# A change to a kernel

A Trainium2 kernel in Tile for eight cores. Each change is traced through the code before it is run; then its result is given, and at the end why.

## The inputs

From the reference program:

~~~python
kernel_name = 'mk_vit_tower_cls_d1_tok_img512_r4_086c2f'
~~~

The reference program's inputs, by name, type and shape, before any split over the cores:

~~~text
x: bfloat16 [64, 2, 104, 104]
cls_tok: bfloat16 [1, 1, 128]
L0_tok_gamma: bfloat16 [10, 104, 104]
L0_tok_beta: bfloat16 [10, 104, 104]
L0_tok_W: bfloat16 [128, 10, 8, 8]
L0_tok_b: bfloat16 [128]
L0_attn_Wq: bfloat16 [128, 128]
L0_attn_Wk: bfloat16 [128, 128]
L0_attn_Wv: bfloat16 [128, 128]
L0_attn_memory0: bfloat16 [128, 128]
L0_ffn_W: bfloat16 [7, 160, 160]
L0_ffn_b: bfloat16 [7, 160]
~~~

## The kernel

This version passes the check below. Lines that stand in the diff are not repeated here, as marked.

~~~python
from concourse import mybir
import concourse.bass as bass
import concourse.tile as tile
import numpy as np
import ml_dtypes
from concourse.replica_groups import logical_to_physical_core_id, CoreAddress, get_dma_mask_from_physical
BF = mybir.dt.bfloat16
F32 = mybir.dt.float32
AL = mybir.AluOpType
AF = mybir.ActivationFunctionType
G = [list(range(8))]
# ... lines 12 to 18 stand in the diff
    return {}
def _consts():
    bf = ml_dtypes.bfloat16
    ca = np.zeros((128, 288), dtype=bf)
    for p in range(128):
        ca[p, p] = 1
    for s in range(2):
        for b in range(64):
            ca[64 * s + b, 128 + 2 * b + s] = 1
    for g in range(5):
# ... lines 29 to 35 stand in the diff
                cb[q * 4 + k * 2 + s, (2 * q + s) * 64:(2 * q + s) * 64 + 64] = 1
    for p in range(128):
        cb[p, 512 + p % 64] = 1
        cb[p, 512 + 64 + p % 64] = 1
    cen = np.eye(128) - 1.0 / 128
    cb[:, 640:768] = cen.astype(bf)
    for b in range(64):
        cb[b, 768 + b] = 1
    cb[:, 832] = 1.0 / 128
    for q in range(4):
# ... lines 46 to 51 stand in the diff
        sr = min(2 * r, 11)
        for s in range(2):
            row = sr + s
            ok = (r <= 5) or (r == 6 and s == 1)
            for half in range(2):
                w = 1.0 if (row == 0 and half == 0) or (row == 12 and half == 1) else 2.0
                ct[r, 64 * s:64 * s + 64, half] = (1 + 2 * w) if ok else 0
                ct[r, 64 * s:64 * s + 64, 2 + half] = -w if ok else 0
            ct[r, 64 * s:64 * s + 64, 4] = 0.0 if ok else 1e30
            for c in range(2):
                for i in range(8):
                    for j in range(8):
                        px = c * 64 + i * 8 + j
                        for g in range(1, 5):
                            down = g >= 3
                            right = g in (2, 4)
                            if down and row == 0 and i < 4:
                                gm[r, px, g, :, s] = 0
                            if (not down) and row == 12 and i >= 4:
                                gm[r, px, g, :, s] = 0
                            if (not right) and j < 4:
                                gm[r, px, g, 0, s] = 0
                            if right and j >= 4:
                                gm[r, px, g, 12, s] = 0
    ct[:, :, 6:136] = gm.reshape(8, 128, 130)
    cm = np.zeros((128, 15, 128), dtype=bf)
    for k in range(7):
        for p in range(128):
            cm[p, k, p] = 1
    return ca, cb, ct, cm
def kernel(tc, ins, outs):
    nc = tc.nc
    out = outs[0]
    V, S, P, T = nc.vector, nc.scalar, nc.gpsimd, nc.tensor
    ET = mybir.EngineType
    ca_np, cb_np, ct_np, cm_np = _consts()
    cad = nc.inline_tensor(ca_np, name="cad")
    cbd = nc.inline_tensor(cb_np, name="cbd")
    ctd = nc.inline_tensor(ct_np, name="ctd")
    cmd = nc.inline_tensor(cm_np.reshape(128, -1), name="cmd")
    with tc.sbuf_pool(name="sbuf", bufs=1) as pool, tc.psum_pool(name="pa", bufs=3) as ppa, tc.psum_pool(name="pb", bufs=3) as ppb, tc.psum_pool(name="pm", bufs=2) as pm:
        def sb(shape, dt, name):
            return pool.tile(shape, dt, name=name)
        def A(shape, dt, name):
            return ppa.tile(shape, dt, name=name, tag="a")
        def B(shape, dt, name):
            return ppb.tile(shape, dt, name=name, tag="b")
        def M(shape, dt, name):
# ... lines 100 to 110 stand in the diff
        W3 = sb([128, 4, 128], BF, "W3")
        brow = sb([1, 128], BF, "brow")
        ccol = sb([128, 1], BF, "ccol")
        crow = sb([64, 128], BF, "crow")
        wsq = sb([1, 2], F32, "wsq")
        sta = sb([128, 8, 2], F32, "sta")
        Sall = sb([128, 8, 128], BF, "Sall")
# ... lines 118 to 158 stand in the diff
            selc = [ca[0:20, 256:266], ca[0:20, 266:276]]
            mk = cb[0:16, 0:512].rearrange("p (q b) -> p q b", b=64)
            cen = cb[:, 640:768]
# ... lines 162 to 179 stand in the diff
            gps = []
            def gtrans(k):
                g = M([128, 13, 10], F32, f"gps{k}")
                for j in range(13):
                    for c in range(2):
                        T.matmul(g[64 * c:64 * c + 64, j], gmx[k][:, j], selc[c], start=True, stop=True)
                gps.append(g)
            gtm = sb([128, 5, 13, 2], BF, "gtm")
# ... lines 188 to 220 stand in the diff
                n = b - a
                pe = al([128, n, 64, 2], BF, f"pe{h}")
                p0 = al([128, n + 1, 64, 2], BF, f"p0{h}")
                p1 = al([128, n + 1, 64, 2], BF, f"p1{h}")
                for k in range(n):
                    T.matmul(pe[:, k], xp[:, a + k], perm, is_transpose=True)
                if h == 0:
                    gtrans(0)
                for k in range(n + 1):
                    T.matmul(p0[:, k], xq[0][:, a + k], perm, is_transpose=True)
                for k in range(n + 1):
                    T.matmul(p1[:, k], xq[1][:, a + k], perm, is_transpose=True)
                return [pe[:, 0:n], p1[:, 0:n], p1[:, 1:n + 1], p0[:, 0:n], p0[:, 1:n + 1]]
            def gam(h, srcs, g):
                a, b = HALF[h]
                V.tensor_tensor(gx[:, g, a:b], srcs[g], gtm[:, g, a:b].unsqueeze(2).broadcast_to([128, b - a, 64, 2]), AL.mult)
# ... lines 237 to 260 stand in the diff
            WX = sb([128, 2, 128], BF, "WX")
            MP = sb([128, 2, 128], BF, "MP")
            WvT = sb([128, 128], BF, "WvT")
            Y = sb([128, 2, 128], BF, "Y")
# ... lines 265 to 275 stand in the diff
                if cv[c] is None:
                    cv[c] = al([128, b - a, 128], F32, f"cv{c}")
# ... lines 278 to 291 stand in the diff
            T.matmul(mp2[:, 0], Y[:, 0], cen, start=True, stop=True)
            T.matmul(mp2[:, 1], cen, Y[:, 1], start=True, stop=True)
            T.matmul(mp2[:, 2], cen, WX[:, 1], start=True, stop=True)
            Y2 = sb([128, 128], BF, "Y2")
            McT, P0cT = MP[:, 0], MP[:, 1]
            S.copy(Y2[:], mp2[:, 0])
            S.copy(P0cT, mp2[:, 1])
            S.activation(WvT[:], mp2[:, 2], AF.Copy, scale=0.01)
# ... lines 300 to 307 stand in the diff
            sps = M([128, 128], F32, "sps")
# ... lines 309 to 320 stand in the diff
            V.tensor_scalar(dg[:, 0], d64, ms[:, 0:1], None, AL.mult)
            V.tensor_scalar(dg[:, 1], d64, ms[:, 1:2], None, AL.mult)
            for k in range(2):
# ... lines 324 to 329 stand in the diff
            V.tensor_tensor(St[:], mk, srow[:].unsqueeze(1).broadcast_to([16, 8, 64]), AL.mult)
            V.reciprocal(ms[:, 7:8], ms[:, 3:4])
            V.scalar_tensor_tensor(ms[:, 5:6], ms[:, 3:4], 1e-5, pf[:, 4:5], AL.mult, AL.add)
            epc = ms[:, 5:6]
            hX = sb([128, 13, 128], BF, "hX")
            Ux = sb([128, 13, 128], BF, "Ux")
            sq = sb([128, 13, 128], BF, "sq")
            ht = sb([128, 13, 128], BF, "ht")
            hz = sb([128, 13, 128], BF, "hz")
            vv = sb([128, 13, 128], BF, "vv")
            t1 = sb([128, 13], F32, "t1")
            t2 = sb([128, 13], F32, "t2")
            e2 = sb([128, 13], F32, "e2")
            vs = sb([128, 13], F32, "vs")
            rsd = sb([128, 13], F32, "rsd")
            zd = sb([128, 13], F32, "zd")
            Fb = sb([128, 3, 2, 128], BF, "Fb")
            St_b = sb([128, 128], BF, "St_b")
            T0b = sb([128, 128], BF, "T0b")
            def corr(c):
                n = CH[c][1] - CH[c][0]
                T.matmul(cv[c][:].rearrange("p j t -> p (j t)"), GB[:, c], St[:, 0:2 * n], start=False, stop=True)
            corr(0)
            corr(1)
            corr(2)
            conv(3, B, GO)
            corr(3)
            stp = B([128, 2, 13], F32, "stp")
            vp = [None] * 4
            tp = [None] * 2
            def tok(c):
                a, b = CH[c]
                for j in range(a, b):
                    T.matmul(tp[c // 2][:, j - CH[c // 2 * 2][0]], hX[:, j], ident, is_transpose=True)
                for j in range(a, b):
                    T.matmul(vp[c][:, j - a], hX[:, j], WvT[:], start=True, stop=True)
            def stats(c):
                a, b = CH[c]
                for j in range(a, b):
                    T.matmul(stp[:, 0, j:j + 1], hX[:, j], o128, start=True, stop=True)
                for j in range(a, b):
                    T.matmul(stp[:, 1, j:j + 1], sq[:, j], o128, start=True, stop=True)
            def chain(a, b):
                V.tensor_copy(t1[:, a:b], stp[:, 0, a:b])
                V.tensor_tensor(t1[:, a:b], t1[:, a:b], t1[:, a:b], AL.mult)
                V.scalar_tensor_tensor(t2[:, a:b], stp[:, 1, a:b], epc, t1[:, a:b], AL.add, AL.subtract)
                V.reciprocal(vs[:, a:b], t2[:, a:b])
            def vsc(c):
                a, b = CH[c]
                V.tensor_tensor(vv[:, a:b], vp[c][:], vs[:, a:b].unsqueeze(2).broadcast_to([128, b - a, 128]), AL.mult)
            def hte(eng, c):
                a, b = CH[c]
                q0 = CH[c // 2 * 2][0]
                (S.copy if eng is S else V.tensor_copy)(ht[:, a:b], tp[c // 2][:, a - q0:b - q0])
            def facc(c):
                a, b = CH[c]
                for j in range(a, b):
                    for s in range(2):
                        T.matmul(Fp[s][:], ht[64 * s:64 * s + 64, j], vv[64 * s:64 * s + 64, j], start=(j == 0), stop=(j == b - 1), skip_group_check=True)
            def uproj(c, al):
                a, b = CH[c]
                up = al([128, b - a, 128], F32, f"up{c}")
                T.matmul(up[:].rearrange("p j t -> p (j t)"), McT, hX[:, a:b].rearrange("p j t -> p (j t)"), start=True, stop=True)
                return up
            def hxe(eng, c):
                a, b = CH[c]
                (S.copy if eng is S else V.tensor_copy)(hX[:, a:b], cv[c][:])
            def sqe(eng, c):
                a, b = CH[c]
                if eng is S:
                    S.activation(sq[:, a:b], cv[c][:], AF.Square)
                else:
                    eng.tensor_tensor(sq[:, a:b], hX[:, a:b], hX[:, a:b], AL.mult)
            hxe(S, 0)
            hxe(V, 2)
            sqe(S, 0)
            tp[0] = A([128, 7, 128], BF, "tpA")
            vp[0] = A([128, 4, 128], F32, "vp0")
            hxe(S, 1)
            sqe(S, 1)
            tok(0)
            stats(0)
            hxe(V, 3)
            sqe(V, 2)
            sqe(V, 3)
            vp[1] = A([128, 3, 128], F32, "vp1")
            tok(1)
            stats(1)
            hte(S, 0)
            hte(S, 1)
            chain(0, 7)
            tp[1] = B([128, 6, 128], BF, "tpB")
            vp[2] = B([128, 4, 128], F32, "vp2")
            tok(2)
            stats(2)
            vsc(0)
            hte(S, 2)
            Fp = [M([128, 128], F32, f"Fp{s}") for s in range(2)]
            vp[3] = A([128, 2, 128], F32, "vp3")
            tok(3)
            stats(3)
            facc(0)
            vsc(1)
            chain(7, 13)
            hte(S, 3)
            S.copy(Fb[:, 0, 0], Fp[0][:])
            S.copy(Fb[:, 0, 1], Fp[1][:])
            facc(1)
            vsc(2)
            S.copy(Fb[:, 1, 0], Fp[0][:])
            S.copy(Fb[:, 1, 1], Fp[1][:])
            up0 = uproj(0, A)
            up1 = uproj(1, A)
            vsc(3)
            facc(2)
            S.copy(Fb[:, 2, 0], Fp[0][:])
            S.copy(Fb[:, 2, 1], Fp[1][:])
            facc(3)
            S.copy(T0b[:], Fp[0][:])
            V.tensor_tensor(St_b[:], Fp[1][:], T0b[:], AL.add)
            cc.remote_dma_broadcast_einops(Sall[:], St_b[:], remote_sem=sems[1], repeat="R p f -> S p R f")
            S.copy(Ux[:, 0:4], up0[:])
            V.tensor_copy(Ux[:, 4:7], up1[:])
            up2 = uproj(2, B)
            up3 = uproj(3, B)
            S.copy(Ux[:, 7:11], up2[:])
# ... lines 456 to 489 stand in the diff
            def scores(c, grp, eng):
                a, b = CH[c]
                n = b - a
                ncols = sum(n - jj for jj in grp) * 64
                scp = A([128, ncols], F32, f"scp{c}_{grp[0]}")
                scs = sb([128, ncols], BF, f"scs{c}_{grp[0]}")
                off = 0
                for jj in grp:
                    w = (n - jj) * 64
                    for s in range(2):
                        T.matmul(scp[64 * s:64 * s + 64, off:off + w], hX[:, a + jj, 64 * s:64 * s + 64], Ux[:, a + jj:b, 64 * s:64 * s + 64], start=True, stop=True)
                    for q in range(jj, n):
                        offm[(c, jj, q)] = (scs, off + 64 * (q - jj))
                    off += w
                (S.copy if eng is S else V.tensor_copy)(scs[:], scp[:])
            def base_(c, al):
                a, b = CH[c]
                n = b - a
                po = al([128, n, 128], F32, f"po{c}")
                pos[c] = po
                for j in range(n):
                    T.matmul(po[:, j], hX[:, a + j], P0cT, start=(j == 0), stop=False)
            def fbase(c):
                a, b = CH[c]
                for j in range(b - a):
                    for s in range(2):
                        T.matmul(pos[c][64 * s:64 * s + 64, j], Ux[:, a + j, 64 * s:64 * s + 64], Fb[:, c - 1, s], start=False, stop=False)
            def apply_(c):
                a, b = CH[c]
                for j in range(b - a):
                    for jj in range(j + 1):
                        scs, off = offm[(c, jj, j)]
                        for s in range(2):
                            T.matmul(pos[c][64 * s:64 * s + 64, j], scs[64 * s:64 * s + 64, off:off + 64], vv[64 * s:64 * s + 64, a + jj], start=False, stop=False)
            def resid(c):
                a, b = CH[c]
                T.matmul(pos[c][:].rearrange("p j t -> p (j t)"), ident, hz[:, a:b].rearrange("p j t -> p (j t)"), start=False, stop=False)
            scores(0, [0, 1], S)
            scores(0, [2, 3], V)
            scores(1, [0, 1, 2], S)
            base_(0, B)
            base_(1, B)
            base_(2, B)
            fbase(1)
            fbase(2)
            scores(2, [0, 1], V)
            scores(2, [2, 3], S)
# ... lines 537 to 550 stand in the diff
            def pfin(c):
                a, b = CH[c]
                for j in range(b - a):
                    for s in range(2):
                        T.matmul(pos[c][64 * s:64 * s + 64, j], Ux[:, a + j, 64 * s:64 * s + 64], Pb[:, s], start=False, stop=(j == b - a - 1))
            def bstat(c):
                a, b = CH[c]
                for j in range(b - a):
                    V.bn_stats(bn[:, a + j], pos[c][:, j])
            sm = sb([128, 13, 2], F32, "sm")
            def small(a, b):
                q = slice(a, b)
                V.tensor_tensor(sm[:, q], bn[:, q, 1:3], bn[:, q, 4:6], AL.add)
                V.tensor_tensor(f[:, 1, q], bn[:, q, 1], bn[:, q, 4], AL.subtract)
                V.tensor_tensor(f[:, 3, q], sm[:, q, 1], e2[:, q], AL.add)
                V.scalar_tensor_tensor(f[:, 1, q], f[:, 1, q], 32.0, f[:, 1, q], AL.mult, AL.mult)
                V.tensor_tensor(f[:, 3, q], f[:, 3, q], f[:, 1, q], AL.add)
                V.reciprocal(f[:, 3, q], f[:, 3, q])
                S.activation(f[:, 4, q], f[:, 3, q], AF.Sqrt, scale=128.0)
            def small2(a, b):
                q = slice(a, b)
                V.scalar_tensor_tensor(f[:, 5, q], sm[:, q, 0], -0.5, f[:, 4, q], AL.mult, AL.mult)
                V.tensor_tensor(f[:, 4, q], f[:, 4, q], rsd[:, q], AL.add)
            def fin(c, engs):
                a, b = CH[c]
                for j in range(b - a):
                    A_, B_ = f[:, 4, a + j:a + j + 1], f[:, 5, a + j:a + j + 1]
                    if engs[j] is S:
                        S.activation(o[:, a + j], pos[c][:, j], AF.Identity, bias=B_, scale=A_)
                    else:
                        V.tensor_scalar(o[:, a + j], pos[c][:, j], A_, B_, AL.mult, AL.add)
            resid(0)
            pfin(0)
            resid(1)
            pfin(1)
            bstat(0)
            small(0, 4)
            bstat(1)
            small2(0, 4)
            fin(0, [S, S, S, V])
            small(4, 7)
            base_(3, A)
            fbase(3)
            apply_(2)
            apply_(3)
            resid(2)
            pfin(2)
            resid(3)
            pfin(3)
            bstat(2)
            small2(4, 7)
            fin(1, [S, S, V])
            bstat(3)
            small(7, 13)
            small2(7, 13)
            fin(2, [S, V, S, V])
            fin(3, [S, V])
            cp2 = M([64, 128], F32, "cp2")
            T.matmul(cp2[:], cls[:], P0cT, start=True, stop=False)
            T.matmul(cp2[:], ucl[:], scl[:], start=False, stop=True)
            V.scalar_tensor_tensor(h2c[:], cp2[:], cst[:, 7:8], crow[:], AL.mult, AL.add, accum_out=ch[:, 0:1])
            S.activation(cjk[:], h2c[:], AF.Square, accum_out=ch[:, 1:2])
            V.tensor_scalar(ch[:, 0:2], ch[:, 0:2], 1.0 / 128, None, AL.mult)
            V.tensor_tensor(ch[:, 2:3], ch[:, 0:1], ch[:, 0:1], AL.mult)
            V.scalar_tensor_tensor(ch[:, 1:2], ch[:, 1:2], 1e-5, ch[:, 2:3], AL.add, AL.subtract)
            V.reciprocal(ch[:, 1:2], ch[:, 1:2])
            S.activation(ch[:, 2:3], ch[:, 1:2], AF.Sqrt)
            V.scalar_tensor_tensor(ch[:, 3:4], ch[:, 0:1], -1.0, ch[:, 2:3], AL.mult, AL.mult)
# ... lines 619 to 625 stand in the diff
                if me == 0:
                    cc.wait_entry_barrier(synchronizes=[oa[:]])
                    def store(eng, src, r, a, b):
                        if r == 6:
                            eng.dma_start(out=outv[:, 157 + a:157 + b, :], in_=src[64:128, a:b])
                            return
# ... lines 632 to 641 stand in the diff
                            for r in rs:
                                m = get_dma_mask_from_physical(logical_to_physical_core_id(base + r, 0), tgt)
# ... lines 644 to 650 stand in the diff
                    pa = CoreAddress.from_physical(tgt)
                    mask = get_dma_mask_from_physical(myp, tgt)
                    for k, (a, b) in enumerate(PIECES):
                        cc.remote_dma(oa[:, me, a:b], o[:, a:b], remote_sem=sems[2 + 2 * k + far], pid=pa.pnc, routing_id=pa.rid, dma_engine_mask=mask)
~~~

## The check

Each version is built for the chip and then run in the instruction-level simulator with its race detector on. The run must end, and the outputs must be finite and agree with the reference within bounds. A version can fail by a data race, a semaphore race, a deadlock, NaN or inf, wrong values, a read of memory that it has not written, or a refusal by the build. The simulator fills memory that was never written with NaN and refuses most reads of bytes that still belong to an earlier tile. Tile gives a tile its slot at its first write; tiles of one tag take their slots in the order in which the code first writes them, while other ready work may be reordered; a deadlock over slots is found when the kernel is built.

## Change 1, to the kernel above

~~~diff
--- before.py
+++ after.py
@@ -12,7 +12,7 @@
 AX = mybir.AxisListType.X
 CH = [(0, 4), (4, 7), (7, 11), (11, 13)]
 HALF = [(0, 7), (7, 13)]
-PIECES = [(0, 4), (4, 7), (7, 13)]
+PIECES = [(0, 7), (7, 13)]
 GO = [0, 3, 4, 1, 2]
 NPIX = 10.0 * 104 * 104
 def input_shard_spec():
@@ -29,7 +29,7 @@
         for c in range(2):
             for s in range(2):
                 ca[g * 4 + c * 2 + s, 256 + c * 10 + g * 2 + s] = 1
-    cb = np.zeros((128, 896), dtype=bf)
+    cb = np.zeros((128, 976), dtype=bf)
     for q in range(4):
         for k in range(2):
             for s in range(2):
@@ -46,6 +46,19 @@
         for s in range(2):
             cb[:, 836 + q * 4 + s] = -1
             cb[:, 852 + q * 4 + 2 + s] = 1
+    for q in range(16):
+        for sx in range(2):
+            cb[0, 896 + q * 4 + 2 + sx] = 1
+    for c in range(2):
+        for i in range(8):
+            for j in range(8):
+                px = c * 64 + i * 8 + j
+                h = 0 if i < 4 else 1
+                cb[px, 960 + h] = 1
+                if j < 4:
+                    cb[px, 960 + 4 + 2 + h] = 1
+                else:
+                    cb[px, 960 + 8 + 2 + h] = 1
     ct = np.zeros((8, 128, 136), dtype=bf)
     gm = np.ones((8, 128, 5, 13, 2), dtype=bf)
     for r in range(8):
@@ -100,11 +113,12 @@
             return pm.tile(shape, dt, name=name, tag="m")
         x = ins["x"][:, :, :, :].rearrange("b c i j -> b c (i j)")
         gb_in = [ins[n][:, :, :].rearrange("g i j -> g (i j)") for n in ("L0_tok_gamma", "L0_tok_beta")]
-        xs = sb([128, 8 + 3328 + 8], BF, "xs")
-        xm = xs[:, 8:8 + 3328].rearrange("p (c f) -> p c f", c=2)
+        xs = [sb([128, 8 + 1664 + 8], BF, f"xs{c}") for c in range(2)]
+        xm = [t[:, 8:8 + 1664] for t in xs]
+        wz = sb([128, 512], BF, "wz")
         gmr = [sb([20, 832], BF, f"gmr{k}") for k in range(2)]
         ca = sb([128, 288], BF, "ca")
-        cb = sb([128, 896], BF, "cb")
+        cb = sb([128, 976], BF, "cb")
         ct = sb([128, 136], BF, "ct")
         mi = sb([128, 8, 128], BF, "mi")
         W = sb([128, 640], BF, "W")
@@ -118,41 +132,49 @@
         oa = sb([128, 8, 13, 128], BF, "oa")
         o = sb([128, 13, 128], BF, "o")
         GX = {ET.PE, ET.Activation, ET.DVE, ET.Pool}
-        S.dma_start(out=ca[:], in_=cad[:])
-        for arm in tc.SwitchCoreId([ET.SP], n=128):
+        def img(c, off, n):
+            v = x[:, c, 0:n]
+            return bass.AP(v.tensor, v.offset + off, [list(v.ap[0]), [1, n]])
+        for arm in tc.SwitchCoreId([ET.SP, ET.Activation], n=128):
             r = arm.logical % 8
             r0 = min(2 * r, 11) * 832
             D = nc.sync.dma_start
+            S.dma_start(out=gmr[0][:], in_=gb_in[0][:, r0:r0 + 1664].rearrange("g (s f) -> g s f", s=2))
             if r == 0:
-                D(out=xm[0:64, :, 416:1664], in_=x[:, :, r0:r0 + 1248])
-                D(out=xm[64:128], in_=x[:, :, r0 + 416:r0 + 2080])
-                D(out=xm[0:64, :, 0:416], in_=x[:, :, 0:416])
-            elif r <= 5:
-                D(out=xm[0:64], in_=x[:, :, r0 - 416:r0 + 1248])
-                D(out=xm[64:128], in_=x[:, :, r0 + 416:r0 + 2080])
+                D(out=xm[0][0:64, 416:1664], in_=img(0, r0, 1248))
+                D(out=xm[0][0:64, 0:416], in_=img(0, 0, 416))
             else:
-                D(out=xm[0:64], in_=x[:, :, r0 - 416:r0 + 1248])
-                D(out=xm[64:128, :, 0:1248], in_=x[:, :, r0 + 416:r0 + 1664])
-                D(out=xm[64:128, :, 1248:1664], in_=x[:, :, 10400:10816])
-            D(out=gmr[0][:], in_=gb_in[0][:, r0:r0 + 1664].rearrange("g (s f) -> g s f", s=2))
+                D(out=xm[0][0:64], in_=img(0, r0 - 416, 1664))
+            D(out=xm[0][64:128], in_=img(0, r0 + 416, 1664))
+            D(out=xm[1][0:64], in_=img(1, r0 - 416, 1664))
+            if r >= 6:
+                D(out=xm[1][64:128, 0:1248], in_=img(1, r0 + 416, 1248))
+                D(out=xm[1][64:128, 1248:1664], in_=img(1, 10400, 416))
+            else:
+                D(out=xm[1][64:128], in_=img(1, r0 + 416, 1664))
             D(out=ct[:], in_=ctd[r])
             D(out=gmr[1][:], in_=gb_in[1][:, r0:r0 + 1664].rearrange("g (s f) -> g s f", s=2))
             D(out=mi[:].rearrange("p k f -> p (k f)"), in_=cmd[:, (7 - r) * 128:(7 - r) * 128 + 1024])
+        S.dma_start(out=ca[:], in_=cad[:])
         for i, n in enumerate(["L0_attn_Wq", "L0_attn_Wk", "L0_attn_Wv", "L0_attn_memory0"]):
             P.dma_start(out=W3[:, (0, 1, 3, 2)[i]], in_=ins[n][:, :])
         ncol = len(PIECES)
         with tc.collective(replica_groups=G, shared_outs=[sta[:], Sall[:], oa[:]], sems=2 + 2 * ncol) as cc, tc.manual_schedule(engines=GX):
             sems = cc.sems
-            S.dma_start(out=W[:], in_=ins["L0_tok_W"][:, :, :, :].rearrange("e c i j -> e (c i j)"))
-            S.dma_start(out=cb[:], in_=cbd[:])
-            P.dma_start(out=crow[:], in_=ins["cls_tok"][0, :, :].broadcast_to([64, 128]))
-            P.dma_start(out=ccol[:], in_=ins["cls_tok"][0, :, :].rearrange("o e -> e o"), allow_slow_non_contiguous=True)
-            P.dma_start(out=brow[:], in_=ins["L0_tok_b"][:].unsqueeze(0))
+            nc.sync.dma_start(out=W[:], in_=ins["L0_tok_W"][:, :, :, :].rearrange("e c i j -> e (c i j)"))
+            nc.sync.dma_start(out=cb[:], in_=cbd[:])
             gt = sb([128, 5, 16, 2, 2], BF, "gt")
+            P.memset(wz[:], 0.0)
             V.memset(wsq[:], 1.0)
-            V.memset(xs[:, 0:8], 0.0)
-            V.memset(xs[:, 3336:3344], 0.0)
+            eps7 = sb([128, 1], F32, "eps7")
+            V.memset(eps7[:], 1e-7)
+            for c in range(2):
+                V.memset(xs[c][:, 0:8], 0.0)
+                V.memset(xs[c][:, 1672:1680], 0.0)
             V.memset(gt[:], 0.0)
+            dum = M([128, 512], F32, "dum")
+            for k in range(9):
+                T.matmul(dum[:], wz[:, 0:128], wz[:], start=True, stop=True)
             S.activation(wsq[:, 1:2], wsq[:, 0:1], AF.Sqrt)
             ident = ca[:, 0:128]
             perm = ca[:, 128:256]
@@ -162,18 +184,19 @@
             d64 = cb[:, 768:832]
             o128 = cb[:, 832:833]
             selk = [cb[:, 836:852], cb[:, 852:868]]
+            krow = cb[0:1, 896:960]
+            wcol = cb[:, 960:972].rearrange("p (k f) -> p k f", k=3)
             pf = sb([128, 8], F32, "pf")
             cf = sb([128, 128], F32, "cf")
             xp = sb([128, 13, 128], BF, "xp")
             xq = [sb([128, 14, 128], BF, f"xq{a}") for a in range(2)]
-            def relay(eng, dst, w0, w1, row0, col0):
-                for c in range(2):
-                    n = w1 - w0
-                    base = 8 + c * 1664 + row0 * 104 + col0 + 8 * w0
-                    src = xs[:, base:base + 7 * 104 + 8 * n]
-                    src = bass.AP(src.tensor, src.offset, [list(src.ap[0]), [8, n], [104, 8], [1, 8]])
-                    d = dst[:, w0:w1, 64 * c:64 * c + 64].rearrange("p w (i j) -> p w i j", i=8)
-                    (S.copy if eng is S else eng.tensor_copy)(d, src)
+            def relay(eng, dst, w0, w1, row0, col0, c):
+                n = w1 - w0
+                base = 8 + row0 * 104 + col0 + 8 * w0
+                src = xs[c][:, base:base + 7 * 104 + 8 * n]
+                src = bass.AP(src.tensor, src.offset, [list(src.ap[0]), [8, n], [104, 8], [1, 8]])
+                d = dst[:, w0:w1, 64 * c:64 * c + 64].rearrange("p w (i j) -> p w i j", i=8)
+                (S.copy if eng is S else eng.tensor_copy)(d, src)
             gmx = [sb([20, 13, 64], BF, f"gmx{k}") for k in range(2)]
             def grelay(eng, k):
                 eng.tensor_copy(gmx[k][:].rearrange("p w (i j) -> p w i j", j=8), gmr[k][:].rearrange("p (i w j) -> p w i j", i=8, w=13))
@@ -188,33 +211,22 @@
             def gview(k):
                 return gps[k][:].rearrange("p j (g s) -> p g j s", s=2)
             st = sb([128, 2, 4], F32, "st")
-            junk = sb([128, 2, 416], BF, "junk")
-            junk2 = sb([128, 2, 416], BF, "junk2")
-            ej = sb([128, 4, 64], BF, "ej")
-            xh = [xm[:, :, 416 + 416 * h:832 + 416 * h] for h in range(2)]
-            def edge(h):
-                e = xh[h].rearrange("p c (i j) -> p (c i) j", j=104) if False else None
-                base = 8 + 416 + 416 * h
-                src = xs[:, base:base + 1664 + 416]
-                return bass.AP(src.tensor, src.offset, [list(src.ap[0]), [1664, 2], [104, 4], [100, 2], [1, 4]])
+            sqx = sb([128, 13, 128], BF, "sqx")
             (a0, b0), (a1, b1) = HALF
-            relay(V, xp, a0, b0, 4, 0)
-            grelay(V, 0)
-            relay(V, xq[0], a0, b0 + 1, 0, -4)
-            relay(V, xq[1], a0, b0 + 1, 8, -4)
-            for h in range(2):
-                S.activation(junk[:], xh[h], AF.Square, accum_out=st[:, 1, h:h + 1])
-            for h in range(2):
-                P.tensor_copy(ej[:, h].rearrange("p (c i e j) -> p c i e j", c=2, i=4, e=2), edge(h)) if False else None
-            for h in range(2):
-                V.tensor_scalar(junk2[:], xh[h], 1.0, None, AL.mult, AL.add, accum_out=st[:, 0, h:h + 1])
-            for h in range(2):
-                ev = ej[:, h].rearrange("p (c i e j) -> p c i e j", c=2, i=4, e=2)
-                S.activation(ev, edge(h), AF.Copy, accum_out=st[:, 0, 2 + h:3 + h])
-            for h in range(2):
-                S.activation(ej[:, 2 + h], ej[:, h], AF.Square, accum_out=st[:, 1, 2 + h:3 + h])
-            relay(S, xq[1], a1 + 1, b1 + 1, 8, -4)
-            relay(P, xq[0], a1 + 1, b1 + 1, 0, -4)
+            grelay(P, 0)
+            for c in range(2):
+                relay(V, xp, a0, b0, 4, 0, c)
+                relay(V, xp, a1, b1, 4, 0, c)
+                relay(V, xq[0], a0, b0 + 1, 0, -4, c)
+                relay(V, xq[1], a0, b0 + 1, 8, -4, c)
+                relay(P, xq[0], a1 + 1, b1 + 1, 0, -4, c)
+            relay(S, xq[1], a1 + 1, b1 + 1, 8, -4, 0)
+            S.activation(sqx[:, 0:7], xp[:, 0:7], AF.Square)
+            S.activation(sqx[:, 7:13], xp[:, 7:13], AF.Square)
+            relay(S, xq[1], a1 + 1, b1 + 1, 8, -4, 1)
+            P.dma_start(out=crow[:], in_=ins["cls_tok"][0, :, :].broadcast_to([64, 128]))
+            P.dma_start(out=ccol[:], in_=ins["cls_tok"][0, :, :].rearrange("o e -> e o"), allow_slow_non_contiguous=True)
+            P.dma_start(out=brow[:], in_=ins["L0_tok_b"][:].unsqueeze(0))
             gx = sb([128, 5, 13, 64, 2], BF, "gx")
             def trans(h, al):
                 a, b = HALF[h]
@@ -237,24 +249,35 @@
             s0 = trans(0, A)
             V.tensor_tensor(gtm[:], gview(0), ct[:, 6:136].rearrange("p (g j s) -> p g j s", g=5, s=2), AL.mult)
             gam(0, s0, GO[0])
+            V.tensor_copy(pf[:], ct[:, 0:8])
+            S.copy(gt[:, :, 0:13, 0, :], gview(0))
             gam(0, s0, GO[1])
-            V.tensor_copy(pf[:], ct[:, 0:8])
-            V.tensor_tensor(st[:], st[:], pf[:, 0:4].unsqueeze(1).broadcast_to([128, 2, 4]), AL.mult)
             gam(0, s0, GO[2])
+            SS = sb([128, 2, 3, 128], BF, "SS")
+            for k, src in enumerate((xp, sqx)):
+                tx = M([128, 3, 128], F32, f"tx{k}")
+                for j in range(13):
+                    T.matmul(tx[:, 0], src[:, j], ident, start=(j == 0), stop=(j == 12))
+                T.matmul(tx[:, 1], src[:, 0], ident, start=True, stop=True)
+                T.matmul(tx[:, 2], src[:, 12], ident, start=True, stop=True)
+                S.copy(SS[:, k], tx[:])
+            sf = M([128, 2, 4], F32, "sf")
+            for k in range(2):
+                for q in range(3):
+                    T.matmul(sf[:, k], SS[:, k, q], wcol[:, q], start=(q == 0), stop=(q == 2))
+            V.tensor_tensor(st[:], sf[:], pf[:, 0:4].unsqueeze(1).broadcast_to([128, 2, 4]), AL.mult)
+            gam(0, s0, GO[3])
             sp = sb([128, 2], F32, "sp")
             V.tensor_reduce(sp[:], st[:], AX, AL.add)
             cc.remote_dma_broadcast_einops(sta[:], sp[:], remote_sem=sems[0], repeat="R p f -> S p R f")
-            relay(P, xp, a1, b1, 4, 0)
             grelay(P, 1)
             P.tensor_copy(cf[:], cb[:, 512:640])
-            gam(0, s0, GO[3])
             gam(0, s0, GO[4])
             WT = sb([128, 5, 128], BF, "WT")
             wps = M([128, 5, 128], BF, "wps")
             for g in range(5):
                 T.matmul(wps[:, g], W[:, 128 * g:128 * g + 128], ident, is_transpose=True)
             S.copy(WT[:], wps[:])
-            S.copy(gt[:, :, 0:13, 0, :], gview(0))
             s1 = trans(1, B)
             gtrans(1)
             S.copy(gt[:, :, 0:13, 1, :], gview(1))
@@ -265,11 +288,10 @@
             tps = M([128, 2, 128], BF, "tps")
             T.matmul(tps[:, 0], W3[:, 2], ident, is_transpose=True)
             T.matmul(tps[:, 1], W3[:, 3], ident, is_transpose=True)
-            GBp = M([16, 4, 128], F32, "GBp")
-            for c, (a, b) in enumerate(CH):
-                for g in range(5):
-                    T.matmul(GBp[:, c], gt[:, g, a:a + 4].rearrange("p j k s -> p (j k s)"), WT[:, g], start=(g == 0), stop=False)
-                T.matmul(GBp[:, c], selk[1][0:1], brow[:], start=False, stop=True)
+            GTp = M([128, 64], F32, "GTp")
+            for g in range(5):
+                T.matmul(GTp[:], WT[:, g], gt[:, g].rearrange("p j k s -> p (j k s)"), start=(g == 0), stop=False)
+            T.matmul(GTp[:], brow[:], krow, start=False, stop=True)
             cv = [None] * 4
             def conv(c, al, gs):
                 a, b = CH[c]
@@ -278,14 +300,19 @@
                 for g in gs:
                     T.matmul(cv[c][:].rearrange("p j t -> p (j t)"), WT[:, g], gx[:, g, a:b].rearrange("p j b s -> p j s b"), start=(g == GO[0]), stop=False)
             S.copy(WX[:], tps[:])
+            GT = sb([128, 64], BF, "GT")
+            S.copy(GT[:], GTp[:])
             GB = sb([16, 4, 128], BF, "GB")
-            S.copy(GB[:], GBp[:])
             conv(0, A, GO)
             conv(1, A, GO)
+            GBp = M([16, 4, 128], BF, "GBp")
+            for c, (a, b) in enumerate(CH):
+                T.matmul(GBp[:, c], GT[:, 4 * a:4 * a + 16], ident, is_transpose=True)
             mps = M([128, 2, 128], F32, "mps")
             T.matmul(mps[:, 0], W3[:, 0], W3[:, 1], start=True, stop=True)
             T.matmul(mps[:, 1], W3[:, 0], WX[:, 0], start=True, stop=True)
             S.copy(Y[:], mps[:])
+            S.copy(GB[:], GBp[:])
             gam(1, s1, GO[0])
             conv(2, A, GO[0:1])
             mp2 = M([128, 3, 128], F32, "mp2")
@@ -300,8 +327,32 @@
             mp3 = M([128, 128], F32, "mp3")
             T.matmul(mp3[:], Y2[:], cen, start=True, stop=True)
             S.copy(McT, mp3[:])
+            cls = sb([128, 64], BF, "cls")
+            cst = sb([64, 8], F32, "cst")
+            cj = sb([64, 128], F32, "cj")
+            S.activation(cj[:], crow[:], AF.Copy, scale=1.0 / 128, accum_out=cst[:, 2:3])
+            S.activation(cj[:], crow[:], AF.Square, accum_out=cst[:, 1:2])
+            P.tensor_copy(cls[:], ccol[:].broadcast_to([128, 64]))
+            P.tensor_tensor(cst[:, 4:5], cst[:, 2:3], cst[:, 2:3], AL.mult)
+            P.tensor_scalar(cst[:, 3:4], cst[:, 1:2], 1.0 / 128, 1e-5, AL.mult, AL.add)
+            P.tensor_tensor(cst[:, 5:6], cst[:, 3:4], cst[:, 4:5], AL.subtract)
             gam(1, s1, GO[1])
+            V.reciprocal(cst[:, 5:6], cst[:, 5:6])
             conv(2, A, GO[1:2])
+            S.activation(cst[:, 7:8], cst[:, 5:6], AF.Sqrt)
+            P.tensor_scalar(cst[:, 6:7], cst[:, 5:6], 64.0, None, AL.mult)
+            vcl = sb([1, 128], BF, "vcl")
+            ucl = sb([128, 64], BF, "ucl")
+            scl = sb([128, 128], BF, "scl")
+            ocl = sb([64, 128], BF, "ocl")
+            h2c = sb([64, 128], F32, "h2c")
+            ch = sb([64, 4], F32, "ch")
+            cjk = sb([64, 128], F32, "cjk")
+            cps = M([128, 512], F32, "cps")
+            T.matmul(cps[0:1, 0:128], ccol[:], WvT[:], start=True, stop=True)
+            T.matmul(cps[:, 128:192], McT, cls[:], start=True, stop=True)
+            S.activation(vcl[:], cps[0:1, 0:128], AF.Copy, scale=cst[0:1, 6:7])
+            S.copy(ucl[:], cps[:, 128:192])
             cc.wait_inc(sems[0], 16, acquire=[sta[:]])
             tot = sb([128, 2], F32, "tot")
             V.tensor_reduce(tot[:], sta[:].rearrange("p r k -> p k r"), AX, AL.add)
@@ -309,12 +360,12 @@
             T.matmul(sps[:, 0:2], cf[:], tot[:], start=True, stop=True)
             gam(1, s1, GO[2])
             conv(2, A, GO[2:3])
-            ms = sb([128, 8], F32, "ms")
+            ms = sb([128, 10], F32, "ms")
             S.activation(ms[:, 0:2], sps[:, 0:2], AF.Copy, scale=1.0 / NPIX)
-            P.tensor_tensor(ms[:, 2:3], ms[:, 0:1], ms[:, 0:1], AL.mult)
-            P.tensor_tensor(ms[:, 3:4], ms[:, 1:2], ms[:, 2:3], AL.subtract)
-            P.tensor_scalar(ms[:, 3:4], ms[:, 3:4], 1e-7, None, AL.add)
-            S.activation(ms[:, 1:2], ms[:, 3:4], AF.Sqrt)
+            S.activation(ms[:, 2:3], sps[:, 0:1], AF.Copy, scale=-1.0 / NPIX)
+            S.activation(ms[:, 8:9], ms[:, 0:1], AF.Identity, scale=ms[:, 2:3], bias=ms[:, 1:2])
+            S.activation(ms[:, 1:2], ms[:, 8:9], AF.Sqrt, bias=eps7[:])
+            P.tensor_scalar(ms[:, 3:4], ms[:, 8:9], 1e-7, None, AL.add)
             dg = sb([128, 2, 64], BF, "dg")
             gam(1, s1, GO[3])
             conv(2, A, GO[3:4])
@@ -324,6 +375,8 @@
                 T.matmul(sps[0:16, 64:128], selk[k], dg[:, k], start=(k == 0), stop=(k == 1))
             srow = sb([16, 64], BF, "srow")
             S.copy(srow[:], sps[0:16, 64:128])
+            T.matmul(cps[:, 256:384], crow[0:1], vcl[:], start=True, stop=True)
+            S.copy(scl[:], cps[:, 256:384])
             gam(1, s1, GO[4])
             conv(2, A, GO[4:5])
             St = sb([16, 8, 64], BF, "St")
@@ -456,34 +509,9 @@
             V.tensor_copy(Ux[:, 11:13], up3[:])
             S.activation(rsd[:], vs[:], AF.Sqrt)
             S.activation(zd[:], t2[:], AF.Sqrt, scale=ms[:, 7:8])
-            for j in range(13):
+            for j in range(9, 13):
                 P.tensor_scalar(hz[:, j], ht[:, j], zd[:, j:j + 1], None, AL.mult)
-            cls = sb([128, 64], BF, "cls")
-            cst = sb([64, 8], F32, "cst")
-            cj = sb([64, 128], F32, "cj")
-            S.activation(cj[:], crow[:], AF.Copy, scale=1.0 / 128, accum_out=cst[:, 2:3])
-            S.activation(cj[:], crow[:], AF.Square, accum_out=cst[:, 1:2])
-            V.tensor_copy(cls[:], ccol[:].broadcast_to([128, 64]))
-            V.tensor_tensor(cst[:, 4:5], cst[:, 2:3], cst[:, 2:3], AL.mult)
-            V.tensor_scalar(cst[:, 3:4], cst[:, 1:2], 1.0 / 128, 1e-5, AL.mult, AL.add)
-            V.tensor_tensor(cst[:, 5:6], cst[:, 3:4], cst[:, 4:5], AL.subtract)
-            V.reciprocal(cst[:, 5:6], cst[:, 5:6])
-            V.tensor_scalar(cst[:, 6:7], cst[:, 5:6], 64.0, None, AL.mult)
-            S.activation(cst[:, 7:8], cst[:, 5:6], AF.Sqrt)
-            cps = M([128, 512], F32, "cps")
-            T.matmul(cps[0:1, 0:128], ccol[:], WvT[:], start=True, stop=True)
-            T.matmul(cps[:, 128:192], McT, cls[:], start=True, stop=True)
-            vcl = sb([1, 128], BF, "vcl")
-            V.tensor_scalar(vcl[:], cps[0:1, 0:128], cst[0:1, 6:7], None, AL.mult)
-            ucl = sb([128, 64], BF, "ucl")
-            V.tensor_copy(ucl[:], cps[:, 128:192])
-            T.matmul(cps[:, 256:384], crow[0:1], vcl[:], start=True, stop=True)
-            scl = sb([128, 128], BF, "scl")
-            V.tensor_copy(scl[:], cps[:, 256:384])
-            ocl = sb([64, 128], BF, "ocl")
-            h2c = sb([64, 128], F32, "h2c")
-            ch = sb([64, 4], F32, "ch")
-            cjk = sb([64, 128], F32, "cjk")
+            V.tensor_tensor(hz[:, 0:9], ht[:, 0:9], zd[:, 0:9].unsqueeze(2).broadcast_to([128, 9, 128]), AL.mult)
             pos = [None] * 4
             offm = {}
             scal = [A, A, A]
@@ -537,14 +565,14 @@
             scores(3, [0, 1], V)
             apply_(0)
             apply_(1)
-            pxp = M([128, 2, 128], F32, "pxp")
+            pxp = M([128, 128], F32, "pxp")
+            T.matmul(pxp[:], ident, scl[:], start=True, stop=False)
             cc.wait_inc(sems[1], 16, acquire=[Sall[:]])
-            T.matmul(pxp[:], ident, scl[:].unsqueeze(1).broadcast_to([128, 2, 128]), start=True, stop=False)
-            T.matmul(pxp[:, 1], ident, T0b[:], start=False, stop=False)
-            for k in range(8):
-                T.matmul(pxp[:], mi[:, k], Sall[:, k].unsqueeze(1).broadcast_to([128, 2, 128]), start=False, stop=(k == 7))
+            for k in range(7):
+                T.matmul(pxp[:], mi[:, k], Sall[:, k], start=False, stop=(k == 6))
             Pb = sb([128, 2, 128], BF, "Pb")
-            S.copy(Pb[:], pxp[:])
+            S.copy(Pb[:, 0], pxp[:])
+            V.tensor_tensor(Pb[:, 1], pxp[:], T0b[:], AL.add)
             V.tensor_scalar(e2[:], t2[:], 1.28e-3, None, AL.mult)
             bn = sb([128, 13, 6], F32, "bn")
             f = sb([128, 8, 13], F32, "f")
@@ -619,7 +647,7 @@
             V.tensor_scalar(ch[:, 2:3], ch[:, 2:3], 1.0, None, AL.add)
             V.tensor_scalar(ocl[:], h2c[:], ch[:, 2:3], ch[:, 3:4], AL.mult, AL.add)
             outv = out[:, :, :]
-            for arm in tc.SwitchCoreId([ET.Pool, ET.SP, ET.Activation], n=128):
+            for arm in tc.SwitchCoreId([ET.Pool, ET.SP], n=128):
                 me = arm.logical % 8
                 base = arm.logical - me
                 tgt = logical_to_physical_core_id(base, 0)
@@ -632,10 +660,8 @@
                         t0 = 1 + 26 * r
                         dst = outv[:, t0:t0 + 26, :].rearrange("b (s t) e -> s b t e", s=2)[:, :, a:b, :].rearrange("s b t e -> s b (t e)")
                         eng.dma_start(out=dst, in_=src[:, a:b].rearrange("p t e -> p (t e)"))
-                    for (a, b) in PIECES:
+                    for k, (a, b) in enumerate(PIECES):
                         store(nc.sync, o, 0, a, b)
-                    nc.sync.dma_start(out=outv[:, 0, :], in_=ocl[:])
-                    for k, (a, b) in enumerate(PIECES):
                         for far in range(2):
                             rs = [1, 2, 3] if not far else [4, 5, 6]
                             tot_inc = 0
@@ -644,7 +670,8 @@
                                 tot_inc += bin(m).count("1")
                             cc.wait_inc(sems[2 + 2 * k + far], tot_inc, acquire=[oa[:, rs[0]:rs[-1] + 1, a:b]])
                             for r in rs:
-                                store(nc.sync if r % 2 else S, oa[:, r], r, a, b)
+                                store(nc.sync if r % 2 else P, oa[:, r], r, a, b)
+                    nc.sync.dma_start(out=outv[:, 0, :], in_=ocl[:])
                 elif me <= 6:
                     far = 1 if me >= 4 else 0
                     myp = logical_to_physical_core_id(arm.logical, 0)
~~~

### Trace

1. Hunks in diff order.
- `PIECES` becomes two ranges, so `sems=2 + 2 * ncol` gives 6.
- `cb` widens to 976, adding `krow` (896:960) and `wcol` (960:972).
- `xs` becomes two tiles. `wz` is new, and image loads go through `img`.
- `gmr[0]` loads on the Activation queue inside the arm, `W` and `cb` move to SP, and the `cls_tok` and bias loads move later on Pool.
- Tag "m" gains `dum`, `tx0`, `tx1`, `sf`, `GTp`; `GBp` becomes bf16 transposes. `relay` goes per channel.
- Statistics go through `sqx`, `SS` and `sf`.
- The class-token work moves ahead of `sps`. `ms` grows to 10 columns.
- `hz` is split between Vector and Pool.
- `pxp` shrinks to [128,128] and sums 7 terms. `Pb[:, 1]` is made on Vector.
- The final stores use SP and Pool.

2. Image bounds. Does `img(1, r0 - 416, 1664)` leave the tensor at r=0? Channel 1 starts 10816 elements into an image, so it starts at 10400, inside channel 0. The values are finite but belong to other rows. They fill the four rows above row 0, for which `if down and row == 0 and i < 4` zeroes gamma; the statistics use `xp`, which is relaid from row 4 on. At r=6, r0=9152: channel 0 runs to 9152+416+1664=11232, into channel 1, below 21632. Channel 1 is cut into 1248 (ending at 10816) and 416 from 10400. At r=5, 8320+416+1664=10400. All in bounds.

3. `relay` bounds. Row 0, col -4, w0=0 starts at 4, inside the cleared 0:8. The last case, row 8, w0=8, n=6, has base 8+832-4+64=900 and ends at 900+728+48=1676, within the pad cleared at 1672:1680. Coverage: `xp` 0:7 and 7:13 on V; `xq[0]` 0:8 on V and 8:14 on P; `xq[1]` 0:8 on V and 8:14 on S, for both channels. No byte is read unwritten.

4. Statistics algebra. `T.matmul(tx[:, 0], src[:, j], ident, ...)` gives pixel-by-(s,b) sums over 13 windows; `tx[:, 1]` and `tx[:, 2]` give windows 0 and 12. `wcol` k=0 puts i<4 and i>=4 in columns 0 and 1. k=1 takes j<4 (image columns 0-3) into 2+h; k=2 takes j>=4 (columns 100-103) into 2+h. The removed `edge` read steps `[100, 2]` with four elements, the same columns. Result order [sum, square] x 4 matches `pf[:, 0:4]`. bf16 rounding of `sqx` and `SS` is about 0.4% per entry at most and averages over many pixels.

5. Accumulation bits. Could `tx[:, 1]` with `start=True` spoil `tx[:, 0]`? The Trainium skill's PSUM page says first_mm clears bits, not data, over the bank; group 0 has already stopped at j=12, so its data stands. `sf[:, 0]` likewise ends at q=2 before `sf[:, 1]` starts. The three `cps` regions are one-matmul groups.

6. Tag "m", two slots, in order: dum, gps0, tx0, tx1, sf, wps, gps1, tps, GTp, GBp, mps, mp2, mp3, cps, sps, Fp0, Fp1, pxp, cp2. `dum` has no reader. `tx1` needs `gps0` freed: its readers are the V `gtm` product and `S.copy(gt[:, :, 0:13, 0, :], gview(0))`, now ahead of the `SS` copies on S. Left at its old place behind the `WT` copy it would have closed a cycle; it was moved. `sf` needs the first `SS` copy, `wps` the second. `gps1` needs V's `st` product, which depends on no later PE work. `GTp` needs `gview(1)` copied, `GBp` needs `WX`, `mps` needs `GT`, `mp2` needs `Y`. S runs WX, GT, Y, GB, and Y needs only `mps`. No cycle there.

7. `cps` and `sps`, held together. `cps` takes a slot once `mp2` has been copied out, `sps` after `McT`. On S: `vcl`, `ucl`, the `ms` chain, `srow`, `scl`. `vcl` needs `cst[0:1, 6:7]` from Pool, which needs V's reciprocal placed after `gam(1, s1, GO[1])`, which needs Pool's subtract and S's two `cj` activations; both come earlier on their queues. PE's third `cps` matmul follows the second `sps` group and needs `vcl`, already passed on S. `Fp` comes after `scl`. It drains.

8. Early startup. PE's `dum` matmuls need only Pool's memset. Pool waits for `sp` in the broadcast before `grelay(P, 1)`; `sp` needs V, S and PE work written before `gtrans(1)`, so that wait is met. `sqx` on S waits for V's `xp` relays, which wait on loads only.

9. `GT`. WT as stationary gives [e, 64] with j,k,s order; `brow` against `krow` adds bias where k=1, matching the old `selk[1]`. `GT[:, 4 * a:4 * a + 16]` reaches at most 60 for a=11. Windows 13-15 are zero from the `gt` memset, as before. The transpose output dtype equals its input, bf16.

10. `ms`. Column 8 = m*(-m)+E, column 1 = sqrt(column 8 + 1e-7), column 3 = column 8 + 1e-7: the old values. Pool reads only `ms` in SBUF. Pool's class operands (`cls`, `ccol`, `cst`) are SBUF too. Is a tensor scale legal on `vcl`'s `AF.Copy`? The ScalarE page allows scale as a per-partition pointer; it notes Copy has its own operand handling without spelling it out, so a small doubt stays.

11. `pxp`. `mi[:, k]` is `cm[7-r+k]`, identity only for 7-r+k<7, so k<r; k=7 never counts and dropping it is exact. The wait on `sems[1]` still precedes the first read of `Sall`. `Pb[:, 1]` adds `T0b` on V with one PSUM input; S and V both read this bank, and Tile orders same-bank engine pairs.

12. `hz`. V writes 0:9 and Pool 9:13, together all 13; `zd` is written by S before both in code, and `resid` comes after. `cls`, `ucl`, `scl`, `ocl`, `h2c`, `ch`, `cjk` are all defined before use.

13. Output. Semaphore indices run 2+2k+far, up to 5 of 6. Sender and receiver use the same `PIECES`. Stores now go from SP or Pool, both in the switch's engine list, after `cc.wait_inc` with `acquire` of the same `oa` range. Even r was on a hardware queue, so no cast was involved and Pool can issue it. Activation has no store left, consistent with its removal. Pieces 0:7 and 7:13 cover `o`.

14. Space. Added are roughly `wz` 1 KiB, `sqx` 3.3 KiB and `SS` 1.5 KiB, with `junk`, `junk2` and `ej` removed: small growth.

15. Weighing. No printed line yields a fault. The riskiest new access is the `tx`/`sf` traffic through the two "m" slots, closed by the earlier `gview(0)` copy on S. The remaining doubt is the pointer scale with Copy. The forecast is that the kernel passes.

Verdict before the run: it passes the check (chance of passing: 82 in 100).

### Result

The version passed the check.

## Why change 1 passed

A near version deadlocked:

~~~text
concourse.bass_interp.DeadlockException: Deadlock detected!
Tile Fp1_1628 (needed by I-1639, InstMatmult from kernel.py::439) is waiting for a slot of tag 'm' of pool 'pm' (bufs=2); all of that tag's slots are held by Fp0_1627, cps_1503.
If the tiles on a line above must be live at the same time, raise bufs= for their tag or give some of them another tag.
Core 0, ins I-1640, InstMatmult from kernel.py::439 deadlocked waiting for instruction I-1639, InstMatmult from kernel.py::439 to start in instruction I-1640
Core 0, ins I-1641, InstMatmult from kernel.py::439 deadlocked waiting for instruction I-1640, InstMatmult from kernel.py::439 to start in instruction I-1641
[cut]
~~~

From that version to this one:

~~~diff
--- before.py
+++ after.py
@@ -376,4 +376,6 @@
             srow = sb([16, 64], BF, "srow")
             S.copy(srow[:], sps[0:16, 64:128])
+            T.matmul(cps[:, 256:384], crow[0:1], vcl[:], start=True, stop=True)
+            S.copy(scl[:], cps[:, 256:384])
             gam(1, s1, GO[4])
             conv(2, A, GO[4:5])
@@ -511,6 +513,4 @@
                 P.tensor_scalar(hz[:, j], ht[:, j], zd[:, j:j + 1], None, AL.mult)
             V.tensor_tensor(hz[:, 0:9], ht[:, 0:9], zd[:, 0:9].unsqueeze(2).broadcast_to([128, 9, 128]), AL.mult)
-            T.matmul(cps[:, 256:384], crow[0:1], vcl[:], start=True, stop=True)
-            S.copy(scl[:], cps[:, 256:384])
             pos = [None] * 4
             offm = {}
~~~

The place most likely to break is tag `m`, whose pool has two slots. In code order `cps`, `sps`, `Fp0` and `Fp1` follow one another, so each `Fp` tile needs `sps` or `cps` to have had its last access first.

Two lines keep this right. `T.matmul(cps[:, 256:384], crow[0:1], vcl[:], ...)` and `S.copy(scl[:], cps[:, 256:384])` stand straight after the `srow` copy, long before `Fp = [M(...)]` and `facc(0)`. They need `vcl` and `crow`, which do not depend on `Fp`. After them nothing touches `cps`.

In the near version the same two lines stood after the `hz` product, so the last use of `cps` came later than `facc(0)`. The message fits exactly: `Fp1_1628` waits, and both slots are held by `Fp0_1627` and `cps_1503`. `Fp0` had taken the slot of `sps`. I-1639, the first matmul into `Fp1`, could not start, and I-1640 and I-1641 queue behind it. The `cps` matmul that would lead to the release was behind them in TensorE's order.

The deciding rule comes from the message and the code: a tile keeps its slot until its last access, and that access must not sit behind an instruction waiting for the slot.

On a chip. No chip run of this version is shown, and a pass in the simulator leaves that open.

The trace in hindsight. Step 7 decided it: "`Fp` comes after `scl`. It drains." That is the exact relation the near version broke. Step 6 is false in a remark taken up below. Step 15 ranked the `tx`/`sf` traffic as the riskiest access, while the near run shows `cps` against `Fp1`, which step 7 had already closed. The recounted numbers hold: 10400 and 11232 in step 2, 1676 in step 3, 60 in step 9, index 5 of 6 in step 13. Step 6 is wrong that `tx1` needs `gps0` freed and that the `gview(0)` copy at its old place would close a cycle. The message shows that a waiting tile takes whichever slot is free, since `Fp0` took the slot of `sps` while the older `cps` still held its own. With `gps0` held, `tx1`, `sf` and `wps` could pass through the other slot in turn, as the first `SS` copy, the second `SS` copy and the `st` product release it, and none of these waits for the `WT` copy. The earlier `gview(0)` copy is therefore not what closes the `tx`/`sf` risk in step 15. The pass settles step 10's doubt about a pointer scale with Copy for the build and simulator only.

To carry over. When a multi-use PSUM tile is created earlier in a two-slot tag, check that its last read is written before the first write of the tiles that need its slot, counting every tile of that tag in code order.
